# A change to a kernel

A Trainium2 kernel in raw Bass. Each change is traced through the code before it is run; then its result is given, and at the end why.

## The inputs

From the reference program:

~~~python
kernel_name = 'mk_seq_preln_d1_jaxref_r8_8495e8'
~~~

The reference program's inputs, by name, type and shape:

~~~text
L0_attn_x: float32 [4, 1024, 256]
L0_attn_z: float32 [4, 256, 256]
L0_attn_W_bc: float32 [128, 256]
L0_attn_W_dt: float32 [256, 64]
L0_attn_b_dt: float32 [256]
L0_attn_A_log: float32 [256, 32]
L0_attn_D_param: float32 [256]
L0_ffn_conv_w: float32 [256, 2]
L0_ffn_Wq: float32 [256, 128]
L0_ffn_Wk: float32 [256, 128]
L0_ffn_Wv: float32 [256, 256]
L0_ffn_Wg: float32 [256, 256]
L0_ffn_router_w: float32 [16, 16, 2]
L0_ffn_Wout: float32 [256, 256]
~~~

## The kernel

This version passes the check below. Parts that the changes do not touch are left out, as marked.

~~~python
import math
from contextlib import ExitStack
import concourse.bass as bass
from concourse import mybir
F32 = mybir.dt.float32
BF16 = mybir.dt.bfloat16
ALU = mybir.AluOpType
ACT = mybir.ActivationFunctionType
AX = mybir.AxisListType
B, L, D, N, R = 4, 1024, 256, 32, 64
P = 128
EPS = 1e-5
LT = L // P
EARLY = 2
CT = 4
TC = 32
TS = 16
CHUNKS = L // TC
SUBS = TC // TS
# ... lines 20 to 23 left out
GROUPS = 4
GD = D // GROUPS
DQ, DG = 4, D // 4
UNIT_DG = 4
UNITS = DG // UNIT_DG
STEPS = SUBS * GROUPS
UNITS_PER_STEP = UNITS // STEPS
TERMS = 6
# ... lines 32 to 38 stand in the diff
DU_SIDE = TC // 4 * DU_ROW
BANK = 512
H, HK, HV = 16, 8, 16
DK = H * HK
TURNS = 4
COL_V, COL_K = 0, D
COL_DIFF = COL_K + TURNS * DK
COL_Q = COL_DIFF + H
COL_G = COL_Q + DK
WCOLS = COL_G + D
ROPE_BASE = 10000.0
def sub(t, p0, n, off, *dims, pstep=1):
    a = t[p0:p0 + 1]
    return bass.AP(a.tensor, a.offset + off, [[a.ap[0][0] * pstep, n], *[list(d) for d in dims]])
def dram(t, off, *dims):
    return bass.AP(t.tensor, off, [list(d) for d in dims])
def build(nc, x, W_bc, W_dt, b_dt, A_log, D_param, conv_w, Wq, Wk, Wv, Wg, router_w, Wout, out):
    ctx = ExitStack()
    with ctx:
        def sb(name, shape, dt=F32):
            return ctx.enter_context(nc.sbuf_tensor(name, shape, dt))
        def sem(name):
# ... lines 61 to 67 stand in the diff
        base_d = scratch("base", [B, L, D], F32)
        y_d = scratch("y", [4, CHUNKS * 32, TP, D], F32)
# ... lines 70 to 76 left out
        STATE_AT = (3 * HALF_CHUNK, 4 * HALF_CHUNK)
        def decay_at(k, s):
            return DECAY_AT[1][k] if s else DECAY_AT[0]
        delta_mov = [sb(f"delta_mov{k}", [P, DQ * TC * DG], BF16) for k in range(2)]
# ... lines 81 to 92 left out
        w_bcT = sb("w_bcT", [P, 4 * N])
        d_bc = sb("d_bc", [P, D])
        small = sb("small", [P, 1074])
        psum = ctx.enter_context(nc.psum_tensor("psum", [P, 8 * BANK], F32))
        def bank(i, n=1):
            return psum[:, i * BANK:(i + n) * BANK]
        names = """own_made pads_zeroed a_sta_zeroed c_sta_zeroed wv_sum wv_mean
# ... lines 100 to 106 stand in the diff
            rd_ready wvT_psum wvT_ready wvd_psum wvd_ready tables_ready f_turned f_turn
            f_x1 f_stats f_aggr f_veps f_rstd f_shift
# ... lines 109 to 111 left out
        S = {n: sem(n) for n in names}
        FIRST = {n: i + 1 for i, n in enumerate("delta du dhi dres dmid dlo uhi_short uhi ures umid_short umid ulo".split())}
        x_loaded = [sem(f"x_loaded{k}") for k in range(2)]
        base_stored = [sem(f"base_stored{k}") for k in range(2)]
        md_loaded = [sem(f"md_loaded{k}") for k in range(2)]
# ... lines 117 to 119 left out
        NEW = 1
        x_t = [slot(8), slot(20)]
        xn = [slot(16), slot(23)]
        xnT = [slot(19), slot(22)]
# ... lines 124 to 129 left out
        dparts = [[half_slot(18, 0), half_slot(18, 1), half_slot(11, 1)],
                  [half_slot(25, 0), half_slot(25, 1), half_slot(22, 1)]]
        uparts = [[slot(19), slot(17), slot(16)], [slot(24), slot(25), slot(21)]]
# ... lines 133 to 136 left out
        bparts = [t[:, 2 * P:8 * P].bitcast(BF16) for t in b_set]
# ... lines 138 to 151 left out
        a_parts = slot(14)[0:DG, 128:320].bitcast(BF16)
# ... lines 153 to 335 left out
        def routing_columns(pe):
# ... lines 337 to 346 left out
            for h in range(2):
                for a in range(2):
                    mm = nc.tensor.matmul(bank(5)[:, h * H:(h + 1) * H], wvT[:, (a * 2 + h) * P:(a * 2 + h + 1) * P],
# ... lines 350 to 353 left out
        def phase_f_pe(pe):
# ... lines 355 to 365 left out
            def project(lt, b, at, col, n):
                for h in range(2):
                    xc = fxcT[lt % 2][:, (h * B + b) * P:(h * B + b + 1) * P]
                    mm = nc.tensor.matmul(psum[:, at:at + n], xc, w_all[:, h * WCOLS + col:h * WCOLS + col + n],
                                          start=(h == 0), stop=(h == 1))
                return mm
            def queries(lt):
# ... lines 373 to 379 left out
                for b in range(B):
                    mm = project(lt, b, 4 * BANK + (B - 1 - b) * DK, COL_Q, DK)
# ... lines 382 to 394 left out
            def gates_01(lt):
                pe.wait_ge(S["f_qk_prod"], B * lt + 2)
                pe.wait_ge(S["f_df"], 2 * lt + 1)
                for b in (0, 1):
                    mm = project(lt, b, 4 * BANK + (1 - b) * D, COL_G, D)
# ... lines 400 to 456 left out
        def phase_f_act(act):
# ... lines 458 to 518 left out
            for i in range(-1, LT + 2):
                main, ahead, done = 0 <= i < LT, i + 1 < LT, 0 <= i - 2
# ... lines 521 to 539 left out
        def phase_f_dve(dve):
# ... lines 541 to 598 left out
            def count(lt, m):
                n, o = (B - m) * H, PAIR_OFF[m]
                dve.wait_ge(S["f_eq"], 3 * lt + min(m + 1, 3))
                if m > 1:
                    dve.wait_ge(S["f_cnt"], 3 * lt + m - 1)
                V.tensor_tensor(fcnt[:, 0:n], feq[:, 0:n] if m == 1 else fcnt[:, 0:n], feq[:, o:o + n], ALU.add)\
                    .then_inc(S["f_cnt"], 1)
# ... lines 606 to 687 left out
            for i in range(-2, LT + 1):
                main, last = 0 <= i < LT, 0 <= i - 1
# ... lines 690 to 765 left out
        def tiles(eng, body):
            body(0, True, True, True, False)
            with eng.Fori(1, LT - EARLY) as it:
                body(it, False, True, True, False)
# ... lines 770 to 785 stand in the diff
        def settle(eng):
            eng.wait_ge(S["weights_loaded"], 16 * 5)
        def b_blocks(k, s):
# ... lines 789 to 797 stand in the diff
                sp_.dma_start(x_t[k].rearrange("p (b d) -> p b d", b=B),
                              dram(x, p * (P * D), (D, P), (L * D, B), (1, D))).then_inc(x_loaded[k], 16)
# ... lines 800 to 803 left out
            sp_.dma_start(a_log_n.rearrange("p (q n) -> p q n", q=DQ),
                          dram(A_log, 0, (N, DG), (DG * N, DQ), (1, N))).then_inc(S["weights_loaded"], 16)
            sp_.dma_start(d_bc[:, :], dram(D_param, 0, (0, P), (1, D))).then_inc(S["weights_loaded"], 16)
            sp_.dma_start(bdt, dram(b_dt, 0, (1, P), (P, 2)), allow_slow_non_contiguous=True)\
                .then_inc(S["weights_loaded"], 16)
            load_x(1, 1)
# ... lines 810 to 816 stand in the diff
            for b in range(B):
                sp_.dma_start(sub(a_sta, b, DQ * TERMS, b * N, (P, DG), (1, N), pstep=B),
                              dram(a_terms_d, 0, (DG * N, DQ * TERMS), (N, DG), (1, N)))\
                   .then_inc(S["a_sta_loaded"], 16)
            def store_base(p, k):
                settle(sp_)
# ... lines 823 to 825 left out
            def store_b(p, k, done):
                settle(sp_)
                sp_.wait_ge(S["blo_ready"], p + 1)
                for s in range(TERMS):
# ... lines 830 to 855 stand in the diff
                    sp_.dma_start(sub(du_mov[k], j * QROWS, QROWS, j // 2 * DU_SIDE, (DU_ROW, TC // 4), (1, DU_ROW)),
                                  dram(du_terms_d, j * DU_ROW + shift_by + c * (TC * DU_ROW),
                                       (L * DU_ROW, QROWS), (4 * DU_ROW, TC // 4), (1, DU_ROW)))\
                        .then_inc(mu_loaded[k], 16)
            def load_b(c, k):
                for j in range(4):
# ... lines 862 to 883 stand in the diff
                settle(sp_)
                sp_.wait_ge(S["y_evac"], c + 1)
                sp_.dma_start(dram(y_d, c * (32 * YROW), (CHUNKS * 32 * YROW, 4), (YROW, 32), (1, YROW)),
                              y_rows[:, :]).then_inc(S["y_stored"], 16)
            def m_tile(lt, first, early, late, last):
                p = lt + 1
                for kk in range(CT):
                    c, k = CT * lt + kk, kk % 2
                    if early and kk == 0:
                        settle(sp_)
# ... lines 894 to 904 stand in the diff
                    if last and kk == 2:
                        settle(sp_)
                        sp_.wait_ge(S["args_ready"], (c + 1) * UNITS)
                        load_f_weights(sp_)
                    if last and kk == 3:
                        settle(sp_)
                        sp_.wait_ge(S["b_ready"], c * STEPS)
                        settle(sp_)
                        sp_.wait_ge(S["y_stored"], 16 * 2 * CT)
                        f_load(sp_, 0, 0)
# ... lines 915 to 930 stand in the diff
                        settle(sp_)
                        sp_.wait_ge(S["b_ready"], (c + 1) * STEPS)
# ... lines 933 to 939 stand in the diff
            phase_f_sync(sp_)
        @block.gpsimd
        def _(pool):
# ... lines 943 to 949 left out
            pool.affine_select(out=own_batch[:, :], in_=own_batch[:, :], compare_op=ALU.is_ge, fill=0.0,
                               base=0, pattern=[[-N, B]], channel_multiplier=1).then_inc(S["own_made"], 1)
            pool.wait_ge(S["own_made"], 2)
            pool.affine_select(out=own_batch[:, :], in_=own_batch[:, :], compare_op=ALU.is_ge, fill=0.0,
                               base=N - 1, pattern=[[N, B]], channel_multiplier=-1).then_inc(S["own_made"], 1)
# ... lines 955 to 972 left out
            def b_low(p, k):
                pool.wait_ge(S["bmid_ready"], p + 1)
                pool.tensor_tensor(b_blocks(k, 2), by_batch(bf[k]), b_blocks(k, 1), ALU.subtract)\
                    .then_inc(S["blo_ready"], 1)
# ... lines 977 to 981 left out
            pool.memset(du_mov[0][:, :].bitcast(F32), 0.0).then_inc(S["du0_zeroed"], 1)
# ... lines 983 to 988 left out
            pool.wait_ge(S["first_parts"], FIRST["ulo"])
# ... lines 990 to 995 left out
            def early_piece(p, n, first):
# ... lines 997 to 1005 left out
                    base_product(p, NEW, xn[NEW])
# ... lines 1007 to 1013 stand in the diff
                    pool.tensor_tensor(delta[NEW], delta[NEW], sp[NEW], ALU.add).then_inc(S["delta_ready"], 1)
# ... lines 1015 to 1022 stand in the diff
                    pool.tensor_tensor(delta[NEW], delta[NEW], dparts[NEW][0], ALU.subtract).then_inc(S["dres_ready"], 1)
                if n == 13:
# ... lines 1025 to 1030 stand in the diff
                if n == 18:
                    pool.wait_ge(S["u_short"], 2 * p)
                    pool.tensor_tensor(du[NEW], du[NEW], u_short[NEW], ALU.subtract).then_inc(S["ulo_ready"], 1)
            def contraction_columns(c, k, kk, first, lt):
                if not (first and kk < 2):
                    pool.wait_ge(S["contract_done"], 2 * c - 2)
                if kk == 0:
                    pool.wait_ge(S["c_ready"], lt + 1)
# ... lines 1039 to 1045 left out
            def m_tile(lt, first, early, late, last):
                for kk in range(CT):
                    c, k = CT * lt + kk, kk % 2
                    start = first and kk == 0
                    for s in range(SUBS):
                        for g in range(GROUPS):
                            G = c * STEPS + s * GROUPS + g
                            unfed = start and s == 0
                            if s == 0:
                                pool.wait_ge(S["exp_done"], c * UNITS + (g + 1) * (UNITS // GROUPS))
# ... lines 1056 to 1058 left out
                            at = decay_at(k, s) + g * GD * TS
                            seg = arena[:, at:at + GD * TS].rearrange("p (d t) -> p d t", t=TS)
                            at = STATE_AT[1 - s] + g * GD * TS
# ... lines 1062 to 1089 left out
        def _(pe):
# ... lines 1091 to 1096 left out
            for h in range(2):
                nc.tensor.transpose(bank(6)[0:R, 256 + h * P:256 + (h + 1) * P],
                                    w_dt_n[:, h * R:(h + 1) * R], ident[:, :])
                last = nc.tensor.transpose(bank(6)[:, h * P:(h + 1) * P], w_bc_n[:, h * P:(h + 1) * P], ident[:, :])
            last.then_inc(S["wT_psum"], 1)
            pe.wait_ge(S["wT_ready"], 1)
            for h in range(2):
                mm = nc.tensor.matmul(bank(7)[:, h * D:(h + 1) * D], w_bc_n[0:R, h * P:(h + 1) * P],
                                      w_dtT, start=True, stop=True)
            mm.then_inc(S["weff_psum"], 1)
            spare(4, 3)
            def xn_transposes(k, h, at):
                for b in range(B):
                    tr = nc.tensor.transpose(bank(at)[:, b * P:(b + 1) * P], xn[k][:, b * D + h * P:b * D + (h + 1) * P],
                                             ident[:, :])
                tr.then_inc(S["xnT_psum"], 1)
# ... lines 1113 to 1125 stand in the diff
                for b in range(2):
                    for h in range(2):
                        o = h * BANK + (2 * r + b) * P
                        tr = nc.tensor.transpose(bank(at)[:, b * D + h * P:b * D + (h + 1) * P], duT[k][:, o:o + P],
                                                 ident[:, :])
                tr.then_inc(S["duT_psum"], 1)
            def first_z(k, half, at):
                z_mul(k, half, at, 0)
                z_mul(k, half, at, 1).then_inc(S["z_psum"], 1)
# ... lines 1135 to 1137 left out
            pe.wait_ge(S["weff_ready"], 1)
            pe.wait_ge(S["xnT_ready"], 2)
# ... lines 1140 to 1146 stand in the diff
            pe.wait_ge(S["ct_ready"], 1)
            c_transpose(0, 1, 0)
            spare(4, 6)
            pe.wait_ge(S["first_parts"], FIRST["du"])
            pe.wait_ge(S["z_taken"], 2)
# ... lines 1152 to 1156 left out
            pe.wait_ge(S["bhi_ready"], 1)
            pe.wait_ge(S["z_taken"], 4)
# ... lines 1159 to 1165 stand in the diff
                if started:
                    pe.wait_ge(S["exp_done"], c * UNITS + u - 1)
                for i in range(UNIT_DG):
                    dg = u * UNIT_DG + i
                    mm = nc.tensor.matmul(
# ... lines 1171 to 1173 left out
                mm.then_inc(S["args_ready"], 1)
                return mm
            def contract(k, s, sets):
                for r in sets:
                    for j in range(4):
                        pi = SETS * s + r
                        mm = nc.tensor.matmul(
                            psum[32 * j:32 * j + 32, 6 * BANK:6 * BANK + TP * D],
                            c_sta[k][:, (pi * 4 + j) * 32:(pi * 4 + j + 1) * 32],
# ... lines 1183 to 1196 stand in the diff
                        pe.wait_ge(S["bhi_ready"], p + 1)
                        pe.wait_ge(S["du_ready"], p)
                    else:
                        pe.wait_ge(S["duT_taken"], 2 * p + 1)
                    du_transposes(NEW, r, 7)
            def early_piece(p, n):
                if n == 20:
                    pe.wait_ge(S["duT_taken"], 2 * p)
# ... lines 1205 to 1209 left out
                if n in (24, 26, 28, 30):
# ... lines 1211 to 1213 left out
                    if half == 1 and h == 0:
                        pe.wait_ge(S["z_taken"], 2 * p + 1)
                    mm = z_mul(NEW, half, 7, h)
                    if h == 1:
                        mm.then_inc(S["z_psum"], 1)
            pe.wait_ge(md_loaded[0], 16 * MD_LOADS)
            for u in range(FIRST_UNITS):
                mm = decay_args(0, 0, u, u >= 2)
            pe.wait_ge(S["duT_taken"], 2)
            pe.wait_ge(S["bhi_ready"], 1)
            pe.wait_ge(S["c_ready"], 1)
            def m_tile(lt, first, early, late, last):
                for kk in range(CT):
# ... lines 1227 to 1229 left out
                    for s in range(SUBS):
                        for g in range(GROUPS):
                            step = s * GROUPS + g
# ... lines 1233 to 1236 left out
                            for half in range(2):
                                for tg in (1, 2, 3, 0):
                                    d0 = g * GD + half * (GD // 2)
                                    o = (pair_bank + half) * BANK + 4 * tg
                                    mm = nc.tensor.matmul(
# ... lines 1242 to 1246 left out
                            for half in range(2):
                                mm = nc.tensor.matmul(
# ... lines 1249 to 1251 left out
                            mm.then_inc(S["b_ready"], 1)
                            if not (start and s == 0):
# ... lines 1254 to 1260 left out
                                if g % 2 == 1:
                                    mm = contract(pk, ps, [g // 2])
                                if g == 3:
# ... lines 1264 to 1273 stand in the diff
                                if ahead and u == 0:
                                    pe.wait_ge(md_loaded[1 - k], 16 * MD_LOADS * (2 * lt + (kk + 1) // 2 + 1))
                                mm = decay_args(c + ahead, (k + ahead) % 2, u, True)
# ... lines 1277 to 1280 left out
            pe.wait_ge(S["scan_done"], CHUNKS * STEPS)
# ... lines 1282 to 1284 left out
        def _(act):
# ... lines 1286 to 1289 left out
            nc.scalar.copy(w_bcT[:, :].rearrange("p (h n) -> p h n", h=2),
                           sub(psum, 0, P, 6 * BANK + R, (P, 2), (1, 2 * N))).then_inc(S["wT_ready"], 1)
# ... lines 1292 to 1316 left out
            def take_cb(p, k, at):
                act.wait_ge(S["bc_psum"], p + 1)
                nc.scalar.copy(ct[k], bank(at)[:, P:2 * P]).then_inc(S["ct_ready"], 1)
                nc.scalar.copy(bf[k], bank(at)[:, 0:P])
                nc.scalar.copy(b_blocks(k, 0), by_batch(bank(at)[:, 0:P])).then_inc(S["bhi_ready"], 1)
            def take_c(p, at, o):
                act.wait_ge(S["cT_psum"], p + 1)
                nc.scalar.copy(c_cur[:, :], bank(at)[:, o:o + P]).then_inc(S["c_ready"], 1)
            def b_middle(p, k):
                act.wait_ge(S["bres_ready"], p + 1)
                nc.scalar.copy(b_blocks(k, 1), by_batch(bf[k])).then_inc(S["bmid_ready"], 1)
            def take_du(p, k, r, at):
                act.wait_ge(S["duT_psum"], 2 * p + r + 1)
                nc.scalar.copy(du[k][:, r * BANK:(r + 1) * BANK].rearrange("p (b d q) -> p b d q", b=2, q=DQ),
                               sub(psum, 0, P, at * BANK, (D, 2), (1, DG), (DG, DQ))).then_inc(S["duT_taken"], 1)
# ... lines 1332 to 1344 left out
                take_du(0, 0, r, 2 + r)
            b_middle(0, 0)
# ... lines 1347 to 1364 stand in the diff
                    sub(arena, 0, P, u * 16 * TS, (TS, 16), (decay_at(k, 1), SUBS), (1, TS)),
                    sub(psum, 0, P, (4 + u % 2) * BANK, (TC, 16), (TS, SUBS), (1, TS)), ACT.Exp)\
                    .then_inc(S["exp_done"], 1)
# ... lines 1368 to 1391 stand in the diff
                if n == 9:
# ... lines 1393 to 1398 stand in the diff
                    nc.scalar.copy(u_short[NEW], du[NEW]).then_inc(S["u_short"], 1)
                if n == 12:
                    act.wait_ge(S["u_short"], 2 * p - 1)
                    act.wait_ge(S["dlo_ready"], p)
                    nc.scalar.copy(uparts[NEW][0], u_short[NEW]).then_inc(S["uhi_ready"], 1)
                if n == 14:
                    act.wait_ge(S["ures_ready"], p)
                    act.wait_ge(S["uhi_ready"], p)
                    nc.scalar.copy(u_short[NEW], du[NEW]).then_inc(S["u_short"], 1)
# ... lines 1408 to 1414 stand in the diff
                    normalise(p, 0)
                if n == 15:
                    normalise(p, 1)
                if n == 20:
                    act.wait_ge(S["umid_ready"], p - 1)
                    act.wait_ge(S["ulo_ready"], p - 1)
                    take_xnT(p, NEW, 0, 7)
                if n == 22:
                    act.wait_ge(S["d_stored"], 16 * D_STORES * (p - 1))
# ... lines 1424 to 1430 stand in the diff
            for u in range(FIRST_UNITS):
                exps(0, 0, u)
            def first_homes_free(u):
                if u == 0:
                    act.wait_ge(base_stored[0], 16)
                if u == 8:
# ... lines 1437 to 1443 stand in the diff
                    start = first and kk == 0
                    for step in range(STEPS):
                        if step == 4 and not start:
                            act.wait_ge(S["contract_done"], 2 * c)
                            if not first or kk > 1:
                                act.wait_ge(S["y_stored"], 16 * (c - 1))
                            y_copy()
                        for ahead, u in units_at(first, kk, step):
                            if ahead and last and kk == 3:
                                continue
                            if ahead and u % (UNITS // GROUPS) == 0:
                                act.wait_ge(S["scan_done"], c * STEPS + u // (UNITS // GROUPS) + 1)
# ... lines 1456 to 1467 stand in the diff
            act.wait_ge(S["y_stored"], 16 * (CHUNKS - 1))
            y_copy()
            phase_f_act(act)
        @block.vector
        def _(dve):
            def zero(t):
                nc.vector.memset(t[:, :].bitcast(F32), 0.0).then_inc(S["zeros_ready"], 1)
# ... lines 1475 to 1510 left out
                nc.vector.tensor_copy(parts[0], t).then_inc(S["first_parts"], 1)
                dve.wait_ge(S["first_parts"], FIRST[high])
                nc.vector.tensor_tensor(t, t, parts[0], ALU.subtract).then_inc(S["first_parts"], 1)
                dve.wait_ge(S["first_parts"], FIRST[rest])
                nc.vector.tensor_copy(parts[1], t).then_inc(S["first_parts"], 1)
                dve.wait_ge(S["first_parts"], FIRST[middle])
                nc.vector.tensor_tensor(parts[2], t, parts[1], ALU.subtract).then_inc(S["first_parts"], 1)
            def made(high):
# ... lines 1519 to 1527 left out
            hi, mid, lo = dparts[0]
            dve.wait_ge(S["sp_ln"], 1)
            nc.vector.tensor_tensor(delta[0], delta[0], sp[0], ALU.add).then_inc(S["first_parts"], 1)
            made("delta")
            nc.vector.tensor_tensor(duT[0], delta[0], xnT[0], ALU.mult).then_inc(S["first_parts"], 1)
            nc.vector.tensor_copy(hi, delta[0]).then_inc(S["first_parts"], 1)
            made("dhi")
            nc.vector.tensor_tensor(delta[0], delta[0], hi, ALU.subtract).then_inc(S["first_parts"], 1)
            made("dres")
            nc.vector.tensor_copy(mid, delta[0]).then_inc(S["first_parts"], 1)
            made("dmid")
            dve.wait_ge(S["duT_psum"], 2)
            nc.vector.tensor_tensor(lo, delta[0], mid, ALU.subtract).then_inc(S["first_parts"], 1)
            hi, mid, lo = uparts[0]
            dve.wait_ge(S["duT_taken"], 2)
            dve.wait_ge(S["bc_psum"], 1)
            nc.vector.tensor_copy(u_short[0], du[0]).then_inc(S["first_parts"], 1)
            made("uhi_short")
            nc.vector.tensor_copy(hi, u_short[0]).then_inc(S["first_parts"], 1)
            nc.vector.tensor_tensor(du[0], du[0], u_short[0], ALU.subtract).then_inc(S["first_parts"], 1)
            made("ures")
            nc.vector.tensor_copy(u_short[0], du[0]).then_inc(S["first_parts"], 1)
            made("umid_short")
            nc.vector.tensor_copy(mid, u_short[0]).then_inc(S["first_parts"], 1)
            nc.vector.tensor_tensor(lo, du[0], u_short[0], ALU.subtract).then_inc(S["first_parts"], 1)
# ... lines 1553 to 1566 left out
            dve.wait_ge(S["a_stored"], 16 * TERMS)
            dve.wait_ge(S["weff_ready"], 1)
            dve.wait_ge(S["base_ready"], 2)
            def m_tile(lt, first, early, late, last):
                for kk in range(CT):
                    c, k = CT * lt + kk, kk % 2
                    for s in range(SUBS):
                        for g in range(GROUPS):
                            step = s * GROUPS + g
                            G = c * STEPS + step
                            dve.wait_ge(S["decay_reset"], G + 1)
                            dve.wait_ge(S["b_ready"], G + 1)
# ... lines 1579 to 1585 stand in the diff
                            nc.vector.tensor_tensor_scan(
                                arena[:, STATE_AT[s] + o:STATE_AT[s] + o + GD * TS],
                                arena[:, decay_at(k, s) + o:decay_at(k, s) + o + GD * TS],
                                psum[:, 2 * (step % 2) * BANK:(2 * (step % 2) + 2) * BANK], 0.0,
# ... lines 1590 to 1610 left out
~~~

## The check

Each version is built for the chip and then run in the instruction-level simulator with its race detector on. The run must end, and the outputs must be finite and agree with the reference within bounds. A version can fail by a data race, a semaphore race, a deadlock, NaN or inf, wrong values, a read of memory that it has not written, or a refusal by the build. The simulator fills memory that was never written with NaN and refuses most reads of bytes that still belong to an earlier tile.

## Change 1, to the kernel above

~~~diff
--- before.py
+++ after.py
@@ -32,7 +32,8 @@
 PARTS = 3
 MOVING_PART = (0, 1, 2, 0, 1, 0)
 STATION_PART = (0, 0, 0, 1, 1, 2)
-RUNS = ((0, 3), (3, 2), (5, 1))
+D_ENTRIES = (0, 1, 0, 2)
+A_STATION = (0, 0, 1, 1, 2, 0)
 ROWS = DQ * TERMS * B
 QROWS = TERMS * B
 DU_ROW = 2 * D
@@ -61,7 +62,7 @@
             return ctx.enter_context(nc.semaphore(name))
         def scratch(name, shape, dt):
             return nc.dram_tensor(name, shape, dt).ap()
-        delta_terms_d = scratch("delta_terms", [LT, PARTS, B, CT, D, TC], BF16)
+        delta_terms_d = scratch("delta_terms", [LT, len(D_ENTRIES), B, CT, D, TC], BF16)
         du_terms_d = scratch("du_terms", [TERMS, B, L, DU_ROW], BF16)
         b_terms_d = scratch("b_terms", [TERMS, B, L, P], BF16)
         a_terms_d = scratch("a_terms", [DQ, TERMS, DG, N], BF16)
@@ -100,7 +101,7 @@
             wv_centred weights_loaded ident_zeroed ident_ready zeros_ready du0_zeroed du1_zeroed wT_psum wT_ready weff_psum weff_ready
             a_exp a_split a_stored a_sta_loaded stats_done var_done veps_ready rstd_ready shift_ready
             first_xn xn_ready xnT_psum xnT_ready z_psum z_abs z_taken bc_psum ct_ready cT_psum c_ready sp_exp sp_ln
-            first_parts d0_stored b0_stored u0_stored b_stored d_stored u_stored
+            first_parts d0_first b0_first u0_first d0_stored b0_stored u0_stored b_stored d_stored uhi_stored u_stored
             delta_ready du_ready dhi_ready dres_ready dmid_ready dlo_ready duT_psum duT_taken u_short uhi_ready ures_ready umid_ready
             ulo_ready bhi_ready bres_ready bmid_ready blo_ready xd_ready base_ready half_ready args_ready exp_done
             b_ready carry_ready decay_reset scan_done contract_done cpad_ready y_evac y_stored fw_loaded
@@ -770,16 +771,12 @@
             body(LT - EARLY, False, False, True, False)
             body(LT - 1, False, False, False, True)
         AHEAD = 2
-        FIRST_UNITS = UNITS // GROUPS
+        FIRST_UNITS = 3 * UNITS // GROUPS
         def units_at(first, kk, step):
-            if first and kk == 0 and step < GROUPS - 1:
-                return [(0, (step + 1) * FIRST_UNITS + i) for i in range(FIRST_UNITS)]
-            if first and kk == 0 and step == GROUPS - 1:
-                return [(1, i) for i in range(2 * UNITS_PER_STEP)]
-            if kk == 0 and step < AHEAD:
-                return []
-            if kk == CT - 1 and step >= AHEAD:
-                edges = (0, 3, 6, 9, 12, 14, UNITS)
+            if first and kk == 0 and step < AHEAD:
+                return [(0, u) for u in range(FIRST_UNITS, UNITS)] if step == 0 else []
+            if kk == 0 and step >= AHEAD:
+                edges = (0, 2, 2, 4, 6, 9, 12)
                 return [(1, u) for u in range(edges[step - AHEAD], edges[step - AHEAD + 1])]
             at = (step - AHEAD) % STEPS * UNITS_PER_STEP
             return [(int(step >= AHEAD), at + i) for i in range(UNITS_PER_STEP)]
@@ -789,9 +786,12 @@
             return sub(bparts[k], 0, P, s * B * P, (P + N, B), (1, N))
         def by_batch(t):
             return t.rearrange("p (b n) -> p b n", b=B)
-        MD_LOADS = DQ * len(RUNS)
+        MD_LOADS = DQ
         MU_LOADS = 8
-        D_STORES = 2 * PARTS
+        D_STORES = 2 * len(D_ENTRIES)
+        D_LATER = D_STORES * (CT - 1)
+        HI_TERMS = MOVING_PART.count(0)
+        MIDLO_TERMS = TERMS - HI_TERMS
         @block.sync
         def _(sp_):
             def load_x(p, k):
@@ -810,7 +810,7 @@
             sp_.wait_ge(S["a_split"], 5)
             for s in range(TERMS):
                 sp_.dma_start(dram(a_terms_d, s * DG * N, (N, DG), (TERMS * DG * N, DQ), (1, N)),
-                              a_parts.rearrange("p (s q n) -> p s q n", s=3, q=DQ)[:, STATION_PART[s]])\
+                              a_parts.rearrange("p (s q n) -> p s q n", s=3, q=DQ)[:, A_STATION[s]])\
                    .then_inc(S["a_stored"], 16)
             sp_.wait_ge(S["a_stored"], 16 * TERMS)
             sp_.wait_ge(S["a_sta_zeroed"], 1)
@@ -830,26 +830,32 @@
                     part = bparts[k][:, STATION_PART[s] * B * P:(STATION_PART[s] + 1) * B * P]
                     sp_.dma_start(dram(b_terms_d, s * (B * L * P) + p * (P * P), (P, P), (L * P, B), (1, P)),
                                   part.rearrange("p (b n) -> p b n", b=B)).then_inc(S[done], 16)
-            def store_delta(p, k, s, done):
+            def store_delta(p, e):
                 for h in range(2):
-                    sp_.dma_start(dram(delta_terms_d, (p * PARTS + s) * (B * CT * D * TC) + h * P * TC,
+                    sp_.dma_start(dram(delta_terms_d, (p * len(D_ENTRIES) + e) * (B * CT * D * TC) + h * P * TC,
                                        (TC, P), (D * TC, B * CT), (1, TC)),
-                                  dparts[k][s][:, h * BANK:(h + 1) * BANK].rearrange("p (c t) -> p c t", t=TC))\
-                        .then_inc(S[done], 16)
-            def store_du(p, part):
+                                  dparts[NEW][D_ENTRIES[e]][:, h * BANK:(h + 1) * BANK]
+                                  .rearrange("p (c t) -> p c t", t=TC)).then_inc(S["d_stored"], 16)
+            def store_first_delta(e, cc, done):
+                for h in range(2):
+                    sp_.dma_start(dram(delta_terms_d, e * (B * CT * D * TC) + cc * (D * TC) + h * P * TC,
+                                       (TC, P), (CT * D * TC, B), (1, TC)),
+                                  dparts[0][D_ENTRIES[e]][:, h * BANK:(h + 1) * BANK]
+                                  .rearrange("p (b c t) -> p b c t", b=B, t=TC)[:, :, cc, :]).then_inc(S[done], 16)
+            def store_du(p, part, done):
                 for s in range(TERMS):
                     if MOVING_PART[s] == part:
                         sp_.dma_start(dram(du_terms_d, s * (B * L * DU_ROW) + p * (P * DU_ROW),
                                            (DU_ROW, P), (L * DU_ROW, B), (1, DU_ROW)),
                                       uparts[NEW][part].bitcast(BF16).rearrange("p (b n) -> p b n", b=B))\
-                            .then_inc(S["u_stored"], 16)
+                            .then_inc(S[done], 16)
             def load_md(lt, cc):
                 k = cc % 2
                 for q in range(DQ):
-                    for row, parts in RUNS:
-                        sp_.dma_start(sub(delta_mov[k], q * QROWS + row * B, parts * B, q * TC * DG, (1, TC * DG)),
-                                      dram(delta_terms_d, lt * (PARTS * B * CT * D * TC) + (cc * D + q * DG) * TC,
-                                           (CT * D * TC, parts * B), (1, TC * DG))).then_inc(md_loaded[k], 16)
+                    sp_.dma_start(sub(delta_mov[k], q * QROWS, QROWS, q * TC * DG, (1, TC * DG)),
+                                  dram(delta_terms_d, lt * (len(D_ENTRIES) * B * CT * D * TC) + (cc * D + q * DG) * TC,
+                                       (B * CT * D * TC, 2), (CT * D * TC, 3 * B), (1, TC * DG)))\
+                        .then_inc(md_loaded[k], 16)
             def load_du(c, k):
                 for j in range(4):
                     shift_by = 1 - j % 2
@@ -862,22 +868,44 @@
                     sp_.dma_start(sub(b_sta[k], j * QROWS, QROWS, 0, (P, TC // 4), (1, P)),
                                   dram(b_terms_d, j * P + c * (TC * P), (L * P, QROWS), (4 * P, TC // 4),
                                        (1, P))).then_inc(mu_loaded[k], 16)
+            sp_.wait_ge(S["first_parts"], FIRST["dhi"])
+            store_first_delta(0, 0, "d0_first")
+            store_first_delta(2, 0, "d0_first")
+            sp_.wait_ge(S["first_parts"], FIRST["dmid"])
+            store_first_delta(1, 0, "d0_first")
+            sp_.wait_ge(S["first_parts"], FIRST["dlo"])
+            store_first_delta(3, 0, "d0_first")
+            for e in range(len(D_ENTRIES)):
+                store_first_delta(e, 1, "d0_stored")
+            sp_.wait_ge(S["zeros_ready"], 1)
+            sp_.wait_ge(S["d0_first"], 16 * D_STORES)
+            load_md(0, 0)
+            for cc in range(2, CT):
+                for e in range(len(D_ENTRIES)):
+                    store_first_delta(e, cc, "d0_stored")
+            sp_.wait_ge(S["du0_zeroed"], 1)
+            sp_.wait_ge(S["u0_first"], 16 * TERMS)
+            load_du(0, 0)
+            sp_.wait_ge(S["b0_first"], 16 * TERMS)
+            load_b(0, 0)
+            for s in range(TERMS):
+                if MOVING_PART[s]:
+                    sp_.dma_start(dram(du_terms_d, s * (B * L * DU_ROW) + TC * DU_ROW,
+                                       (DU_ROW, P - TC), (L * DU_ROW, B), (1, DU_ROW)),
+                                  uparts[0][MOVING_PART[s]].bitcast(BF16)[TC:P, :].rearrange("p (b n) -> p b n", b=B))\
+                       .then_inc(S["u0_stored"], 16)
+            for s in range(TERMS):
+                part = bparts[0][TC:P, STATION_PART[s] * B * P:(STATION_PART[s] + 1) * B * P]
+                sp_.dma_start(dram(b_terms_d, s * (B * L * P) + TC * P, (P, P - TC), (L * P, B), (1, P)),
+                              part.rearrange("p (b n) -> p b n", b=B)).then_inc(S["b0_stored"], 16)
             store_base(0, 0)
-            for s, made in enumerate(("dhi", "dmid", "dlo")):
-                sp_.wait_ge(S["first_parts"], FIRST[made])
-                store_delta(0, 0, s, "d0_stored")
-            sp_.wait_ge(S["zeros_ready"], 1)
-            sp_.wait_ge(S["d0_stored"], 16 * D_STORES)
-            load_md(0, 0)
-            sp_.wait_ge(S["du0_zeroed"], 1)
-            sp_.wait_ge(S["u0_stored"], 16 * TERMS)
-            load_du(0, 0)
-            sp_.wait_ge(S["b0_stored"], 16 * TERMS)
-            load_b(0, 0)
             sp_.wait_ge(S["zeros_ready"], 2)
+            sp_.wait_ge(S["d0_stored"], 16 * D_LATER)
             load_md(0, 1)
             sp_.wait_ge(S["du1_zeroed"], 1)
+            sp_.wait_ge(S["u0_stored"], 16 * TERMS)
             load_du(1, 1)
+            sp_.wait_ge(S["b0_stored"], 16 * TERMS)
             load_b(1, 1)
             store_base(1, 1)
             def store_y(c):
@@ -894,11 +922,13 @@
                         sp_.wait_ge(base_stored[1], 16 * p)
                         load_x(lt + 2, 1)
                     if late and kk == 2:
-                        for part, ready in ((0, "uhi_ready"), (2, "ulo_ready"), (1, "umid_ready")):
-                            settle(sp_)
-                            sp_.wait_ge(S[ready], p)
-                            store_du(p, part)
-                    if not (last and kk >= 2):
+                        settle(sp_)
+                        sp_.wait_ge(S["args_ready"], (c + 1) * UNITS)
+                        store_b(p, NEW, "b_stored")
+                        settle(sp_)
+                        sp_.wait_ge(S["d_stored"], 16 * D_STORES * p)
+                        load_md(p, 0)
+                    elif not (last and kk >= 2):
                         settle(sp_)
                         sp_.wait_ge(S["args_ready"], (c + 1) * UNITS)
                         load_md(lt + (kk + 2) // CT, (kk + 2) % CT)
@@ -915,16 +945,27 @@
                         f_load(sp_, 1, 1)
                     if late and kk == 1:
                         settle(sp_)
+                        sp_.wait_ge(S["dhi_ready"], p)
+                        store_delta(p, 0)
+                        store_delta(p, 2)
+                        settle(sp_)
                         sp_.wait_ge(S["dmid_ready"], p)
-                        store_delta(p, NEW, 0, "d_stored")
-                        store_delta(p, NEW, 1, "d_stored")
+                        store_delta(p, 1)
+                    if not (first and kk == 0):
+                        store_y(c - 1)
+                    if late and kk == 1:
                         settle(sp_)
                         sp_.wait_ge(S["dlo_ready"], p)
-                        store_delta(p, NEW, 2, "d_stored")
-                    if not (first and kk == 0):
-                        store_y(c - 1)
-                    if late and kk == 0:
-                        store_b(p, NEW, "b_stored")
+                        store_delta(p, 3)
+                    if late and kk == 2:
+                        for part, ready, done in ((0, "uhi_ready", "uhi_stored"), (2, "ulo_ready", "u_stored"),
+                                                  (1, "umid_ready", "u_stored")):
+                            settle(sp_)
+                            sp_.wait_ge(S[ready], p)
+                            store_du(p, part, done)
+                            if part == 0:
+                                settle(sp_)
+                                sp_.wait_ge(S["b_stored"], 16 * TERMS * p)
                     if early and kk == 3:
                         store_base(lt + 2, 1)
                     if not (last and kk >= 2):
@@ -933,7 +974,9 @@
                         load_b(c + 2, k)
                         if kk == 2:
                             settle(sp_)
-                            sp_.wait_ge(S["u_stored"], 16 * TERMS * p)
+                            sp_.wait_ge(S["uhi_stored"], 16 * HI_TERMS * p)
+                            settle(sp_)
+                            sp_.wait_ge(S["u_stored"], 16 * MIDLO_TERMS * p)
                         load_du(c + 2, k)
             tiles(sp_, m_tile)
             store_y(CHUNKS - 1)
@@ -1007,7 +1050,7 @@
                 if n == 27:
                     base_sum(p, NEW, xn[NEW])
             def late_piece(p, n):
-                if n == 4:
+                if n == 9:
                     b_rest(p, NEW)
                 if n == 7:
                     pool.wait_ge(S["sp_ln"], p + 1)
@@ -1015,8 +1058,6 @@
                 if n == 8:
                     pool.wait_ge(S["delta_ready"], p)
                     pool.tensor_tensor(duT[NEW], delta[NEW], xnT[NEW], ALU.mult).then_inc(S["du_ready"], 1)
-                if n == 9:
-                    b_low(p, NEW)
                 if n == 10:
                     pool.wait_ge(S["du_ready"], p)
                     pool.wait_ge(S["dhi_ready"], p)
@@ -1025,6 +1066,8 @@
                     pool.wait_ge(S["dmid_ready"], p)
                     pool.tensor_tensor(dparts[NEW][2], delta[NEW], dparts[NEW][1], ALU.subtract)\
                         .then_inc(S["dlo_ready"], 1)
+                if n == 14:
+                    b_low(p, NEW)
                 if n == 15:
                     pool.wait_ge(S["u_short"], 2 * p - 1)
                     pool.tensor_tensor(du[NEW], du[NEW], u_short[NEW], ALU.subtract).then_inc(S["ures_ready"], 1)
@@ -1113,13 +1156,12 @@
             def z_mul(k, half, at, h):
                 return nc.tensor.matmul(bank(at), w_eff[:, h * D + half * P:h * D + (half + 1) * P],
                                         xnT[k][:, h * BANK:(h + 1) * BANK], start=(h == 0), stop=(h == 1))
-            def cb_products(k, at):
-                for b in range(B):
-                    for h in range(2):
-                        mm = nc.tensor.matmul(sub(psum, 0, P, at * BANK + b * N, (P, 2), (1, N)),
-                                              xnT[k][:, h * BANK + b * P:h * BANK + (b + 1) * P],
-                                              w_bcT[:, h * 2 * N:(h + 1) * 2 * N], start=(h == 0), stop=(h == 1))
-                mm.then_inc(S["bc_psum"], 1)
+            def cb_batch(k, at, b):
+                for h in range(2):
+                    mm = nc.tensor.matmul(sub(psum, 0, P, at * BANK + b * N, (P, 2), (1, N)),
+                                          xnT[k][:, h * BANK + b * P:h * BANK + (b + 1) * P],
+                                          w_bcT[:, h * 2 * N:(h + 1) * 2 * N], start=(h == 0), stop=(h == 1))
+                return mm
             def c_transpose(k, at, o):
                 nc.tensor.transpose(bank(at)[:, o:o + P], ct[k], ident[:, :]).then_inc(S["cT_psum"], 1)
             def du_transposes(k, r, at):
@@ -1140,7 +1182,9 @@
             for half in range(2):
                 first_z(0, half, 2 + half)
             pe.wait_ge(S["wT_ready"], 2)
-            cb_products(0, 0)
+            for b in range(B):
+                mm = cb_batch(0, 0, b)
+            mm.then_inc(S["bc_psum"], 1)
             pe.wait_ge(S["first_xn"], 2)
             for h in range(2):
                 xn_transposes(1, h, 4 + h)
@@ -1159,7 +1203,7 @@
             for made in ("uhi", "ures", "umid", "ulo"):
                 pe.wait_ge(S["first_parts"], FIRST[made])
                 spare(6, 0)
-            pe.wait_ge(S["d0_stored"], 16 * D_STORES)
+            pe.wait_ge(S["d0_first"], 16 * D_STORES)
             spare(16, 0)
             pe.wait_ge(S["a_sta_loaded"], 16 * B)
             def decay_args(c, k, u, started):
@@ -1183,14 +1227,22 @@
                             sub(arena, 0, P, STATE_AT[s] + TP * (4 * r + j), (TS, D), (1, TP)),
                             start=(pi == 0), stop=(pi == SETS * SUBS - 1), skip_group_check=True)
                 return mm
-            def own_piece(p, n):
-                if n == 0:
+            def next_piece(p, n, early):
+                if n == CT * STEPS - 1:
                     pe.wait_ge(S["ct_ready"], p + 1)
+                    if early:
+                        pe.wait_ge(S["z_taken"], 2 * p + 4)
+                    else:
+                        pe.wait_ge(S["duT_taken"], 2 * p + 2)
                     c_transpose(NEW, 7, 2 * P)
             def late_piece(p, n):
-                if n == 0:
-                    pe.wait_ge(S["z_taken"], 2 * p + 2)
-                    cb_products(NEW, 7)
+                if n in (0, 2, 4, 6):
+                    if n == 0:
+                        pe.wait_ge(S["z_taken"], 2 * p + 2)
+                        pe.wait_ge(S["c_ready"], p)
+                    mm = cb_batch(NEW, 7, n // 2)
+                    if n == 6:
+                        mm.then_inc(S["bc_psum"], 1)
                 if n in (8, 10):
                     r = (n - 8) // 2
                     if r == 0:
@@ -1264,10 +1316,10 @@
                                     mm.then_inc(S["contract_done"], 1)
                             if late:
                                 late_piece(lt + 1, kk * STEPS + step)
-                            if not first:
-                                own_piece(lt, kk * STEPS + step)
                             if early:
                                 early_piece(lt + 2, kk * STEPS + step)
+                            if late:
+                                next_piece(lt + 1, kk * STEPS + step, early)
                             for ahead, u in units_at(first, kk, step):
                                 if ahead and last and kk == 3:
                                     continue
@@ -1347,18 +1399,25 @@
             act.wait_ge(S["xd_ready"], 2)
             take_z(1, 1, 0, 6)
             take_z(1, 1, 1, 7)
-            for part, ready in enumerate(("uhi", "umid", "ulo")):
-                act.wait_ge(S["first_parts"], FIRST[ready])
+            def store_first_du(part, lo, hi, done):
                 for s in range(TERMS):
                     if MOVING_PART[s] == part:
-                        act.dma_start(dram(du_terms_d, s * (B * L * DU_ROW), (DU_ROW, P), (L * DU_ROW, B), (1, DU_ROW)),
-                                      uparts[0][part].bitcast(BF16).rearrange("p (b n) -> p b n", b=B))\
-                            .then_inc(S["u0_stored"], 16)
+                        act.dma_start(dram(du_terms_d, s * (B * L * DU_ROW) + lo * DU_ROW,
+                                           (DU_ROW, hi - lo), (L * DU_ROW, B), (1, DU_ROW)),
+                                      uparts[0][part].bitcast(BF16)[lo:hi, :].rearrange("p (b n) -> p b n", b=B))\
+                            .then_inc(S[done], 16)
+            act.wait_ge(S["first_parts"], FIRST["uhi"])
+            store_first_du(0, 0, TC, "u0_first")
             act.wait_ge(S["blo_ready"], 1)
             for s in range(TERMS):
-                part = bparts[0][:, STATION_PART[s] * B * P:(STATION_PART[s] + 1) * B * P]
-                act.dma_start(dram(b_terms_d, s * (B * L * P), (P, P), (L * P, B), (1, P)),
-                              part.rearrange("p (b n) -> p b n", b=B)).then_inc(S["b0_stored"], 16)
+                part = bparts[0][0:TC, STATION_PART[s] * B * P:(STATION_PART[s] + 1) * B * P]
+                act.dma_start(dram(b_terms_d, s * (B * L * P), (P, TC), (L * P, B), (1, P)),
+                              part.rearrange("p (b n) -> p b n", b=B)).then_inc(S["b0_first"], 16)
+            act.wait_ge(S["first_parts"], FIRST["umid"])
+            store_first_du(1, 0, TC, "u0_first")
+            act.wait_ge(S["first_parts"], FIRST["ulo"])
+            store_first_du(2, 0, TC, "u0_first")
+            store_first_du(0, TC, P, "u0_stored")
             def exps(c, k, u):
                 act.wait_ge(S["args_ready"], c * UNITS + u + 1)
                 nc.scalar.activation(
@@ -1368,24 +1427,23 @@
             def y_copy():
                 nc.scalar.copy(y_rows[:, :].rearrange("p (u q d) -> p u q d", u=TP, q=DQ),
                                sub(psum, 0, P, 6 * BANK, (1, TP), (TP, DQ), (TP * DQ, DG))).then_inc(S["y_evac"], 1)
-            def own_piece(p, n):
-                if n == 1:
+            def next_piece(p, n):
+                if n == CT * STEPS - 1:
                     act.wait_ge(S["cpad_ready"], TP * CT * p)
                     take_c(p, 7, 2 * P)
             def late_piece(p, n, first):
                 if n == 0:
                     exp_part(p, NEW)
+                if n == 2:
                     ln_part(p, NEW)
-                if n == 1:
+                if n == 6:
                     if not first:
                         act.wait_ge(S["b_stored"], 16 * TERMS * (p - 1))
                     take_cb(p, NEW, 7)
-                if n == 5:
-                    b_middle(p, NEW)
                 if n == 7:
                     act.wait_ge(S["delta_ready"], p)
                     if not first:
-                        act.wait_ge(S["u_stored"], 16 * TERMS * (p - 1))
+                        act.wait_ge(S["u_stored"], 16 * MIDLO_TERMS * (p - 1))
                     nc.scalar.copy(dparts[NEW][0], delta[NEW]).then_inc(S["dhi_ready"], 1)
                 if n == 8:
                     take_du(p, NEW, 0, 7)
@@ -1393,6 +1451,7 @@
                     act.wait_ge(S["dres_ready"], p)
                     nc.scalar.copy(dparts[NEW][1], delta[NEW]).then_inc(S["dmid_ready"], 1)
                 if n == 10:
+                    b_middle(p, NEW)
                     take_du(p, NEW, 1, 7)
                 if n == 11:
                     act.wait_ge(S["duT_taken"], 2 * p + 2)
@@ -1408,7 +1467,6 @@
                 if n == 19:
                     act.wait_ge(S["u_short"], 2 * p)
                     act.wait_ge(S["d_stored"], 16 * D_STORES * p)
-                    act.wait_ge(S["b_stored"], 16 * TERMS * p)
                     nc.scalar.copy(uparts[NEW][1], u_short[NEW]).then_inc(S["umid_ready"], 1)
             def early_piece(p, n):
                 if n == 14:
@@ -1424,7 +1482,7 @@
                     take_xnT(p, NEW, 1, 7)
                 if n == 26:
                     act.wait_ge(S["base_ready"], p + 1)
-                    act.wait_ge(S["u_stored"], 16 * TERMS * (p - 1))
+                    act.wait_ge(S["uhi_stored"], 16 * HI_TERMS * (p - 1))
                     take_z(p, NEW, 0, 7)
                 if n == 30:
                     take_z(p, NEW, 1, 7)
@@ -1437,7 +1495,7 @@
                     act.wait_ge(S["b0_stored"], 16 * TERMS)
                 if u == 12:
                     act.wait_ge(S["first_parts"], FIRST["ulo"])
-                    act.wait_ge(S["d0_stored"], 16 * D_STORES)
+                    act.wait_ge(S["d0_stored"], 16 * D_LATER)
             def m_tile(lt, first, early, late, last):
                 for kk in range(CT):
                     c, k = CT * lt + kk, kk % 2
@@ -1456,12 +1514,12 @@
                             if first and kk + ahead == 1:
                                 first_homes_free(u)
                             exps(c + ahead, (k + ahead) % 2, u)
-                        if not first:
-                            own_piece(lt, kk * STEPS + step)
                         if late:
                             late_piece(lt + 1, kk * STEPS + step, first)
                         if early:
                             early_piece(lt + 2, kk * STEPS + step)
+                        if late:
+                            next_piece(lt + 1, kk * STEPS + step)
             tiles(act, m_tile)
             copy_routing_columns(act)
             act.wait_ge(S["contract_done"], 2 * CHUNKS)
@@ -1579,7 +1637,7 @@
                             if first and kk == 0 and step == 4:
                                 dve.wait_ge(S["u0_stored"], 16 * TERMS)
                             if first and kk == 0 and step == 6:
-                                dve.wait_ge(S["d0_stored"], 16 * D_STORES)
+                                dve.wait_ge(S["d0_stored"], 16 * D_LATER)
                             if g == 0 and not (first and kk == 0):
                                 dve.wait_ge(S["contract_done"], 2 * c + s - 1)
                             o = g * GD * TS
~~~

### Trace

1. The hunks, in order.
   - Constants: `RUNS` is replaced by `D_ENTRIES`/`A_STATION`; `delta_terms_d` gets 4 entries.
   - Semaphores: `d0_first`, `b0_first`, `u0_first`, `uhi_stored` are added.
   - `FIRST_UNITS` goes 4 to 12; `units_at` has a new schedule.
   - `MD_LOADS` becomes 4, `D_STORES` 8, `D_LATER` 24, `HI_TERMS` 3, `MIDLO_TERMS` 3.
   - Sync: first tile's stores are split by chunk; `load_md` is one DMA per q; `store_b` moves to kk 2; `store_du` has two semaphores.
   - Pool: `b_rest` moves to n 9, `b_low` to n 14.
   - PE: `cb_batch` is spread over n 0, 2, 4, 6; the C transpose moves to n 31 of the tile before.
   - ACT: first du/b stores are split; `take_c` moves to n 31, `ln_part` 2, `take_cb` 6, `b_middle` 10; the waits of n 7, 19, 26 change.
   - DVE step 6 waits for `D_LATER`.

2. Do the six products survive? `load_md` reads entries 0,1,2 and then 1,2,3 (outer step one entry, count 2; inner 3*B rows of step CT*D*TC). Through `D_ENTRIES` the moving parts are 0,1,0,1,0,2, against `A_STATION` 0,0,1,1,2,0. The pairs are (0,0),(1,0),(0,1),(1,1),(0,2),(2,0), the same set as before. `a_terms_d` is stored with `A_STATION`, while du keeps `MOVING_PART` and b keeps `STATION_PART`, so values agree.

3. Is the shape legal? Source [2,12,2048], destination [24,2048]: equal counts. `store_y` already pairs [4,32,YROW] with `y_rows[:, :]`, so differing splits build in this code. Destination partitions are in dim 0.

4. First-tile stores. `d0_first` gets 4 entries × 2 halves = 8 = `D_STORES`; `d0_stored` gets 3 chunks × 8 = 24 = `D_LATER`. `load_md(0, 0)` reads chunk 0 only, after `d0_first`; `load_md(0, 1)` waits for 16*24. Does a wait on `d0_stored` alone protect `dparts[0]` from the cc 0 reads? The cc 2 and 3 stores are issued after sync passes `sp_.wait_ge(S["d0_first"], 16 * D_STORES)`, so the full count implies both.

5. `u0_first` gets 3+1+... terms: parts 0, 1, 2 give 3, 2, 1, total 6. `u0_stored` gets 3 from ACT and 3 from sync, total 6; every wait is for the full 96, so two issuing queues do no harm. Sync's stores of rows 32 up follow its `u0_first` wait, which ACT's stores fill only after `FIRST["ulo"]`. Does chunk 0's `load_du` read row 32? `shift_by` is 1 only for j even, whose last row is 30; it ends at element 0 of row 31. Row 31 (j 3) has shift 0. Only rows 0 to 31 are read. `load_b(0, 0)` also ends at row 31, after `b0_first`; `b0_stored` is issued after that wait.

6. Startup cycle? Sync waits for `u0_first`; ACT needs `blo_ready` and `first_parts`, from Pool and DVE. PE's twelve units need `md_loaded[0]`, issued before sync's `u0_first` wait, and `exp_done` from ACT once its DMAs are issued. Nothing printed closes a ring.

7. Chunk 0 units 4 to 11 are now exponentiated before the loop. Can that overwrite live startup data? STATE_AT and the existing waits suggest four units per slot, chunk 0 in slots 0 to 7. PE waits for `FIRST["ulo"]`, the end of the first-parts chain on DVE, before any `decay_args`, and ACT's exp waits for `args_ready`. The printed stored tiles (8, 11, 14, 16 to 20) are outside. Occupants of slots 1, 2, 5, 6 are declared in omitted lines; some risk stays here.

8. `units_at`, run by hand. First chunk: 12 ahead of the loop, 12..15 at step 0. At kk 0, steps 2..7 give 0-1, none, 2-3, 4-5, 6-8, 9-11, then kk 1 steps 0, 1 give 12..15. Other kk give two per step; kk 3 gives 0..11 and the next tile's kk 0 gives 12..15. Each unit occurs once, in order. Units 0, 4, 8 still meet the `scan_done` wait. Unit 12 has ahead 0 and no such wait, now at kk 0 too: its args come from PE after that step's B matmuls. Those reuse banks the scan reads, but their wait is in left-out lines; kk 1 and 2 have the same order.

9. `first_homes_free`: chunk 1 unit 0 (step 2) needs `base_stored[0]`, whose store is now later in sync. Sync needs nothing from ACT beyond the DMAs issued before `exps`, so this only delays. Units 8 and 12 still wait for `b0_stored` and the d0 stores.

10. Steady sync, tile lt, p = lt+1. At kk 1, dhi gives entries 0 and 2, dmid entry 1, dlo entry 3: 8 stores, matching `16 * D_STORES * p`. `store_y(c - 1)` sits between them and needs ACT's `y_copy` at n 12; ACT's first wait on `d_stored` is at n 19. At kk 2 `load_md(p, 0)` waits for args of buffer 0 and for `d_stored`; kk 3 loads chunk 1 by the `elif`.

11. ACT's `b_stored` wait at n 19 is gone. It formerly ordered `load_b` through `umid_ready`. Sync now waits `16 * TERMS * p` itself after storing part 0, before `load_b(c + 2, k)`. Reuse of `bparts` is covered by `take_cb`'s wait for p-1.

12. At n 26 only `uhi_stored` is awaited. Which bytes does `take_z` write? n 12 waits for `dlo_ready` before writing slot 24, which points to delta there; slot 23 would be covered by `base_ready`. Slots 25 and 21 are rewritten at n 7 and 8, after `u_stored` at `MIDLO_TERMS * (p - 1)`. The declarations are left out, so this is an inference.

13. Bank 7. At n 31 PE waits for `z_taken` 2p+4: four at startup plus two per tile through lt+2 gives 2(lt+3), equal. Without early it waits for `duT_taken` 2p+2. `cb_batch` at the next n 0 waits for `c_ready` p, so `take_c`'s read has ended. As the Trainium skill's PSUM page states, `first_mm` clears bits, not data; each batch is a closed pair, and no other bank 7 matmul falls between n 0 and 6. The next reader waits for `bc_psum`.

14. `take_c` overwrites `c_cur` at n 31 after `cpad_ready` TP*CT*p, all pads of tile lt. Pool's columns for kk 3 wait for `contract_done` 2c-2, not for ACT's n 31. No ring. The next tile's Pool waits for `c_ready` lt+1, matched.

15. Pool against ACT: `bhi` n 6, `bres` Pool n 9, `dres` Pool n 10 after `dhi` n 7, ACT dmid n 9, `b_middle` n 10, `dlo` n 13, `b_low` n 14. ACT at n 9 waits for Pool n 10, whose exp count of 12 units was issued by then. It advances. `dlo` overwrites half of xnT's slot 22 only after `dmid_ready`, which follows `take_cb` and so all `cb_batch` reads.

16. Weighing: counts, pairs and moved waits all agree. The riskiest new access is the early exps of units 4 to 11, closed for DVE's startup tiles by `pe.wait_ge(S["first_parts"], FIRST[made])`; next is `take_z` under `uhi_stored`. With no fault found, a pass is expected, a data race being the main alternative.

Verdict before the run: it passes the check (chance of passing: 75 in 100).

### Result

The version passed the check. It also gave the right result on a Trainium2 chip.

## Why change 1 passed

A near version failed with a data race:

~~~text
RaceCondition: Single-core race (core 0)
WRITE(delta_mov0) without proper synchronization with prior op READ(delta_mov0) which is PE instruction #480, but this WRITE is only synchronized with PE instructions through #475. The current op is SDMA packets on HWDGE queue of SP (qSPDynamicHW) engines 0,1 (#124 on engine 0).
Prior Instruction I-2858 :  PE Matmult wait:S[exp_done]>=41 out=[dt.float32@psum_set+2048:[[4096, 128], [1, 128]]] in=[dt.bfloat16@delta_mov0_set+1280:[[8192, 96], [2048, 4], [1, 32]], dt.bfloat16@a_sta_set+5120:[[8192, 96], [1, 128]]] start_tensor_calc=True stop_tensor_calc=True tile_size=(128, 128) tile_position=(0, 0) 
[cut]
~~~

From that version to this one:

~~~diff
--- before.py
+++ after.py
@@ -923,4 +923,6 @@
                         load_x(lt + 2, 1)
                     if late and kk == 2:
+                        settle(sp_)
+                        sp_.wait_ge(S["args_ready"], (c + 1) * UNITS)
                         store_b(p, NEW, "b_stored")
                         settle(sp_)
~~~

The riskiest place is sync at `kk == 2`, where `load_md(p, 0)` refills `delta_mov[0]` while PE may still be reading it for `decay_args` of chunk c. The `if late and kk == 2` branch now replaces the general one, so it must carry its own `sp_.wait_ge(S["args_ready"], (c + 1) * UNITS)`. It does, ahead of `store_b`.

The near version lacks exactly that wait and its `settle`, leaving `store_b`'s `blo_ready` wait and the `d_stored` wait in front of the load, after the `b_ready` wait of kk 1. The message names the pair: SP's DMA writes `delta_mov0` against a PE Matmult reading it, synchronized only through #475 and not #480. The matmult's `S[exp_done]>=41` equals 2*16 + 10 - 1, and offset 1280 is 40*32, so it is chunk 2, unit 10, dg 40. `units_at` places that unit at kk 1, step 7 (n 15). `d_stored` needs nothing later than Pool's `dlo` at n 13, and `blo_ready` nothing later than `b_low` at n 14, so neither proves anything about units 10 to 15. The `b_ready` wait of kk 1, at 16, covers PE only through the B matmuls of n 15, which PE issues before unit 10. In this version the wait value for c = 2 is 48, which every unit of chunk 2 must reach.

The rule comes from the code and the message: a refill of a buffer that another engine reads needs a wait that shows the last read of the old contents done, directly or through what the signalling engine had itself waited for. The semaphore of the data's source does not cover those reads unless what raises it was itself ordered after them.

The trace in hindsight. The forecast was right. Step 10 decided it: "`load_md(p, 0)` waits for args of buffer 0 and for `d_stored`". That is the line whose absence races, though the step gave no value (48 at c = 2) and step 16 ranked other accesses as riskiest.

Step 7 ("some risk stays here"), step 8 (the bank-reuse wait) and step 12 ("an inference") rested on left-out lines. The pass settles those doubts for the simulated order, and the chip run gave the right result.

To carry over. When a refill of a two-slot buffer moves to a new branch, check that the branch still waits for the last read of that slot. A wait for the new data's source to be stored does not cover it unless the store was itself ordered after that read.
